# LayerNorm statistics for x batches 4 to 16 moved to per-step bn_stats/bn_aggr on VectorE, with the rectify schedule, the late split of the first two h tiles and the PE warm-up buffer reworked

A Trainium2 kernel in raw Bass, reviewed for correctness before it was run.

## The reference

~~~python
import numpy as np
import jax
import jax.numpy as jnp
def _softmax(x, axis=-1):
    return jax.nn.softmax(x, axis=axis)
def _gelu(x):
    return jax.nn.gelu(x, approximate=True)
def _silu(x):
    return jax.nn.silu(x)
def _sigmoid(x):
    return jax.nn.sigmoid(x)
def _layernorm(x, axis=-1, eps=1e-05):
    m = jnp.mean(x, axis=axis, keepdims=True)
    v = jnp.var(x, axis=axis, keepdims=True)
    return (x - m) / jnp.sqrt(v + eps)
def _scatter_add(tgt, idx, src, axis=0):
    return tgt.at[idx].add(src)
def _segment_sum(src, seg, n):
    return jax.ops.segment_sum(src, seg, n)
kernel_name = 'mk_adj_preln_d1_adj_r2_4ea8b2'
def setup_inputs(seed: int=0):
    np.random.seed(seed)
    _w = jnp.asarray
    def _rec_inputs():
        import jax
        import jax.numpy as jnp
        _gk = jax.random.key(seed)
        x = -0.0002928 + 1 * jax.random.normal(jax.random.fold_in(_gk, 1), (8192, 128), jnp.float32)
        _w = (1.0 + jnp.arange(8192, dtype=jnp.float32)) ** (-0.5)
        _w = _w / _w.mean()
        _pij = jnp.clip(0.000488281 * _w[:, None] * _w[None, :], 0.0, 1.0)
        _a = jax.random.uniform(jax.random.fold_in(_gk, 2), (8192, 8192)) < _pij
        _a = jnp.logical_or(_a, jnp.eye(8192, dtype=bool))
        _af = _a.astype(jnp.float32)
        _af = _af * jax.random.uniform(jax.random.fold_in(_gk, 3), (8192, 8192), jnp.float32, 0.05, 1)
        adj = _af
        return (x, adj)
    x, adj = _rec_inputs()
    def _L0_gnn_setup():
        import jax, jax.numpy as jnp
        import numpy as np
        N, D_IN, D_OUT = (8192, 128, 128)
        key = jax.random.key(seed)
        k1, k2, k3, k4 = jax.random.split(key, 4)
        x = jax.random.normal(k1, (N, D_IN), dtype=jnp.float32)
        adj = jax.random.uniform(k2, (N, N), dtype=jnp.float32)
        W = jax.random.normal(k3, (D_IN, D_OUT), dtype=jnp.float32) / np.sqrt(D_IN)
        b = jax.random.normal(k4, (D_OUT,), dtype=jnp.float32) * 0.01
        return {'x': x, 'adj': adj, 'W': W, 'b': b}
    _L0_gnn_all = _L0_gnn_setup()
    _L0_gnn_in = {k: v for k, v in _L0_gnn_all.items() if k in ('W', 'b')}
    del _L0_gnn_all
    return {'x': x, 'adj': adj, 'L0_gnn_W': _L0_gnn_in['W'], 'L0_gnn_b': _L0_gnn_in['b']}
def reference(x, adj, L0_gnn_W, L0_gnn_b):
    import jax
    import jax.numpy as jnp
    def _L0_gnn_ref(x, adj, W, b):
        import jax, jax.numpy as jnp
        import numpy as np
        N, D_IN, D_OUT = (8192, 128, 128)
        support = jnp.matmul(x, W)
        out = jnp.matmul(adj, support) + b
        return jax.nn.relu(out)
    h = jnp.maximum(_layernorm(x, axis=-1), 0.0)
    x = x + _L0_gnn_ref(h, adj, L0_gnn_W, L0_gnn_b)
    return x
_drawn_inputs = setup_inputs
def setup_inputs(seed=0):
    import zlib
    import numpy as np
    out = dict(_drawn_inputs(seed))
    spreads = {}
    factors = {'L0_gnn_b': 8.0}
    for name, (base, spread) in spreads.items():
        noise = np.random.default_rng([zlib.crc32(name.encode()), seed]).standard_normal(out[name].shape)
        drawn = base * np.exp(spread * noise) if base else spread * noise
        out[name] = jnp.asarray(drawn.astype(out[name].dtype))
    for name, factor in factors.items():
        out[name] = (out[name] * factor).astype(out[name].dtype)
    return out
~~~

## The kernel before

This version passed the check below.

~~~python
import itertools
from contextlib import ExitStack
import concourse.bass as bass
from concourse import mybir
P = 128
BANK = 512
N = 8192
TILES = N // P
COL_BLOCKS = N // BANK
PSUM_BANKS = 8
WIDTHS = [6, 2, 6, 2]
DEPTHS = [1, 3, 1, 3]
FIRST_BLOCK = [0, 6, 8, 14]
FIRST_BANK = [0, 6, 0, 6]
STEPS = [-(-TILES // d) for d in DEPTHS]
FIRST_STEP = [sum(STEPS[:g]) for g in range(len(WIDTHS))]
ALL_STEPS = sum(STEPS)
LAST = ALL_STEPS - 1
RAW_SLOTS, HIGH_SLOTS, LOW_SLOTS = 4, 3, 2
WIDEST = max(w * d for w, d in zip(WIDTHS, DEPTHS)) * BANK
BATCHES = [(0, 1), (1, 4)] + [(t, t + 4) for t in range(4, TILES, 4)]
SUMMED_BY_DVE = 4
EARLY = 4
FOUR_PASS = 2
NARROW_UNTIL = 24
WARMING = 8
X_SLOTS = 4
Z_SLOTS = 2
DRAIN_AT = [3, 6, 8, 11, 13, 16]
PROJECT_AFTER, FINISH_AFTER, STORE_AFTER = 1, 4, 9
OUT_SLOTS = 2
EPS = 1e-5
HALF = BANK // 2
ALU = mybir.AluOpType
ACT = mybir.ActivationFunctionType
AXIS = mybir.AxisListType
F32 = mybir.dt.float32
F32R = mybir.dt.float32r
def group_of(t):
    return max(g for g in range(len(WIDTHS)) if FIRST_STEP[g] <= t)
def depth_of(t):
    g = group_of(t)
    return min(DEPTHS[g], TILES - (t - FIRST_STEP[g]) * DEPTHS[g])
def split_of(t):
    g = group_of(t)
    if t == 0:
        return [1, 1, 2, 2]
    if g == 0:
        return [3, 3] if t < FOUR_PASS or t >= NARROW_UNTIL else [2, 2, 2]
    return [1] * WIDTHS[g] if t == LAST else [WIDTHS[g]]
def blocks_of(t, i):
    start = sum(split_of(t)[:i])
    return range(start, start + split_of(t)[i])
def columns_of(t, i):
    blocks = blocks_of(t, i)
    deep = depth_of(t) * BANK
    return slice(blocks[0] * deep, (blocks[-1] + 1) * deep)
HALVED_BEFORE = [0] * (FOUR_PASS + 1)
def halved(t, i=None):
    while len(HALVED_BEFORE) <= t:
        HALVED_BEFORE.append(HALVED_BEFORE[-1] + len(split_of(len(HALVED_BEFORE) - 1)))
    return HALVED_BEFORE[t] + (len(split_of(t)) if i is None else i + 1)
def landed(t, i):
    return 16 * len([s for s in range(t % RAW_SLOTS, t + 1, RAW_SLOTS) if i < len(split_of(s))])
def batch_at(t, phase, ahead):
    j = t // 4 + ahead
    return j if t >= FOUR_PASS and t % 4 == phase and j < len(BATCHES) else None
def mean_at(t):
    return batch_at(t, 1, 3) if t >= 5 else None
def variance_at(t):
    return batch_at(t, 3, 3) if t >= 7 else None
def rectified_at(t):
    return 2 if t == 2 else batch_at(t, 3, 2) if t >= 7 else None
def squares_at(t):
    j = batch_at(t, t % 4, 3) if t >= 6 and t % 4 in (2, 3) else None
    if j is None:
        return None
    at = BATCHES[j][0] + (t % 4 - 2) * 2
    return j, range(at, at + 2)
def x_slot(j):
    return max(j - 1, 0) % X_SLOTS
def drained_at(t, after):
    for g in range(len(WIDTHS) - 1):
        for c in range(WIDTHS[g]):
            if FIRST_STEP[g + 1] + DRAIN_AT[c] + after == t:
                return FIRST_BLOCK[g] + c
    return None
def bank_of(n):
    g = max(g for g in range(len(WIDTHS)) if FIRST_BLOCK[g] <= n)
    return FIRST_BANK[g] + n - FIRST_BLOCK[g]
def gnn_layer(nc, x_batches, x_blocks, adj_piece, W, b, out_blocks):
    with ExitStack() as ctx:
        def sb(name, shape, dt=F32):
            return ctx.enter_context(nc.sbuf_tensor(name, shape, dt))
        def sem(name):
            return ctx.enter_context(nc.semaphore(name))
        raw = sb("raw", [P, RAW_SLOTS, WIDEST])
        high = sb("high", [P, HIGH_SLOTS, WIDEST], F32R)
        low = sb("low", [P, LOW_SLOTS, WIDEST], F32R)
        h_high = sb("h_high", [P, TILES, P], F32R)
        h_low = sb("h_low", [P, TILES, P], F32R)
        x_sb = sb("x_sb", [P, X_SLOTS, BANK])
        z_sb = sb("z_sb", [P, Z_SLOTS, BANK])
        squares = sb("squares", [P, 4, P])
        neg_sum = sb("neg_sum", [P, TILES])
        neg_mean = sb("neg_mean", [P, TILES])
        sum_squares = sb("sum_squares", [P, TILES])
        var_eps = sb("var_eps", [P, TILES])
        minus_half = sb("minus_half", [P, TILES])
        rstd = sb("rstd", [P, TILES])
        warm = sb("warm", [P, P])
        unread = sb("unread", [P, 1])
        h_first = sb("h_first", [P, FOUR_PASS, P])
        stats = sb("stats", [P, BATCHES[SUMMED_BY_DVE - 1][1], 6])
        moments = sb("moments", [P, BATCHES[SUMMED_BY_DVE - 1][1], 2])
        W_sb = sb("W_sb", [P, P])
        W_high = sb("W_high", [P, P], F32R)
        W_low = sb("W_low", [P, P], F32R)
        bias = sb("bias", [P, 1])
        sum_high = sb("sum_high", [P, OUT_SLOTS, BANK], F32R)
        sum_low = sb("sum_low", [P, OUT_SLOTS, BANK], F32R)
        neg_bias = sb("neg_bias", [P, 1])
        last_sum = sb("last_sum", [P, BANK])
        banks = ctx.enter_context(nc.psum_tensor("banks", [P, PSUM_BANKS, BANK], F32))
        raw_landed = [[sem(f"raw_landed{s}_{i}") for i in range(4 if s == 0 else 3)] for s in range(RAW_SLOTS)]
        x_landed = [sem(f"x_landed{s}") for s in range(X_SLOTS)]
        x_first_landed = sem("x_first_landed")
        res_landed = [sem(f"res_landed{s}") for s in range(X_SLOTS)]
        params_landed = sem("params_landed")
        constants_ready = sem("constants_ready")
        warm_ready = sem("warm_ready")
        stats_ready = sem("stats_ready")
        moments_ready = sem("moments_ready")
        centre_ready = sem("centre_ready")
        centred = sem("centred")
        h_first_ready = sem("h_first_ready")
        early_high = sem("early_high")
        early_low = sem("early_low")
        summed = sem("summed")
        mean_ready = sem("mean_ready")
        squared = sem("squared")
        var_ready = sem("var_ready")
        rstd_ready = sem("rstd_ready")
        z_ready = sem("z_ready")
        h_high_ready = sem("h_high_ready")
        h_low_ready = sem("h_low_ready")
        W_high_ready = sem("W_high_ready")
        W_low_ready = sem("W_low_ready")
        high_ready = sem("high_ready")
        low_ready = sem("low_ready")
        high_used = sem("high_used")
        products_done = sem("products_done")
        closing_products = sem("closing_products")
        sum_high_ready = sem("sum_high_ready")
        sum_low_ready = sem("sum_low_ready")
        projected = sem("projected")
        neg_bias_ready = sem("neg_bias_ready")
        x_biased = sem("x_biased")
        last_sum_ready = sem("last_sum_ready")
        last_projected = sem("last_projected")
        output_ready = sem("output_ready")
        stored = [sem(f"stored{s}") for s in range(X_SLOTS)]
        block = ctx.enter_context(nc.Block())
        def columns(t):
            g = group_of(t)
            return WIDTHS[g] * depth_of(t) * BANK
        def x_landed_count(j):
            return 16 * len([i for i in range(1, j + 1) if x_slot(i) == x_slot(j)])
        @block.sync
        def _(sp):
            def load_x(j):
                if j == 5:
                    sp.wait_ge(centred, EARLY)
                if j > 5:
                    sp.wait_ge(z_ready, BATCHES[j - X_SLOTS][1] - EARLY)
                sp.dma_start(x_sb[:, x_slot(j), :], x_batches[j]).then_inc(x_landed[x_slot(j)], 16)
            def load_piece(t, i):
                sp.dma_start(raw[:, t % RAW_SLOTS, columns_of(t, i)], adj_piece(t, i)) \
                  .then_inc(raw_landed[t % RAW_SLOTS][i], 16)
            def load_residual(n):
                if n < X_SLOTS:
                    sp.wait_ge(z_ready, TILES - EARLY)
                else:
                    sp.wait_ge(stored[n % X_SLOTS], 16 * (n // X_SLOTS))
                sp.dma_start(x_sb[:, n % X_SLOTS, :], x_blocks[n]).then_inc(res_landed[n % X_SLOTS], 16)
            def store(n):
                sp.wait_ge(output_ready, n + 1)
                sp.dma_start(out_blocks[n], x_sb[:, n % X_SLOTS, :]).then_inc(stored[n % X_SLOTS], 16)
            sp.dma_start(x_sb[:, 0, 0:P], x_batches[0]).then_inc(x_first_landed, 16)
            for i in (0, 2, 3):
                load_piece(0, i)
            for t in range(1, ALL_STEPS):
                if t == 2:
                    load_x(3)
                if mean_at(t) is not None:
                    load_x(mean_at(t))
                if RAW_SLOTS <= t < RAW_SLOTS + FOUR_PASS:
                    sp.wait_ge(products_done, t - RAW_SLOTS + 1)
                if t >= RAW_SLOTS + FOUR_PASS:
                    sp.wait_ge(low_ready, halved(t - RAW_SLOTS))
                for i in range(len(split_of(t))):
                    load_piece(t, i)
                if t == 30:
                    sp.dma_start(W_sb[:, :], W).then_inc(params_landed, 16)
                    sp.dma_start(bias[:, :], b).then_inc(params_landed, 16)
                n = drained_at(t, 0)
                if n is not None:
                    load_residual(n)
                n = drained_at(t, STORE_AFTER)
                if n is not None:
                    store(n)
            for n in range(FIRST_BLOCK[-1], COL_BLOCKS):
                load_residual(n)
            for t in range(ALL_STEPS, ALL_STEPS + STORE_AFTER):
                n = drained_at(t, STORE_AFTER)
                if n is not None:
                    store(n)
            for n in range(FIRST_BLOCK[-1], COL_BLOCKS - 1):
                store(n)
            n = COL_BLOCKS - 1
            sp.wait_ge(output_ready, n + 1)
            sp.dma_start(out_blocks[n][:, 0:HALF], x_sb[:, n % X_SLOTS, 0:HALF]).then_inc(stored[n % X_SLOTS], 16)
            for s in range(X_SLOTS):
                sp.wait_ge(stored[s], 16 * (COL_BLOCKS // X_SLOTS + (s == n % X_SLOTS)))
        @block.gpsimd
        def _(pool):
            nc.gpsimd.memset(minus_half[:, :], -0.5).then_inc(constants_ready, 1)
            pool.wait_ge(constants_ready, 1)
            for j, (first, end) in enumerate(BATCHES):
                pool.wait_ge(var_ready, j + 1)
                nc.gpsimd.tensor_tensor(rstd[:, first:end], var_eps[:, first:end],
                                        minus_half[:, first:end], ALU.pow).then_inc(rstd_ready, 1)
                if j < 2:
                    continue
                pool.wait_ge(rstd_ready, j + 1)
                if j < SUMMED_BY_DVE:
                    pool.wait_ge(centre_ready, j + 1)
                if j == 3:
                    pool.wait_ge(h_first_ready, FOUR_PASS)
                    pool.wait_ge(early_low, EARLY - FOUR_PASS)
                if j > 3:
                    pool.wait_ge(h_low_ready, BATCHES[j - Z_SLOTS][1] - EARLY)
                for t in range(first, end):
                    cols = slice(t % 4 * P, t % 4 * P + P)
                    nc.gpsimd.tensor_scalar(z_sb[:, x_slot(j) % Z_SLOTS, cols],
                                            x_sb[:, x_slot(j), cols],
                                            neg_mean[:, t:t + 1], rstd[:, t:t + 1],
                                            ALU.add, ALU.mult).then_inc(z_ready, 1)
            pool.wait_ge(params_landed, 32)
            nc.gpsimd.tensor_scalar(neg_bias[:, :], bias[:, :], -1.0, None, ALU.mult).then_inc(neg_bias_ready, 1)
            for n in range(COL_BLOCKS):
                pool.wait_ge(res_landed[n % X_SLOTS], 16 * (n // X_SLOTS + 1))
                nc.gpsimd.tensor_scalar(x_sb[:, n % X_SLOTS, :], x_sb[:, n % X_SLOTS, :], bias[:, 0:1], None,
                                        ALU.add).then_inc(x_biased, 1)
        @block.scalar
        def _(act):
            def square(j, tiles):
                act.wait_ge(mean_ready, j - SUMMED_BY_DVE + 1)
                for t in tiles:
                    cols = slice(t % 4 * P, t % 4 * P + P)
                    before = t - BATCHES[SUMMED_BY_DVE][0]
                    if before >= 4:
                        act.wait_ge(squared, before - 3)
                    nc.scalar.activation(squares[:, before % 4, :], x_sb[:, x_slot(j), cols], ACT.Square,
                                         bias=neg_mean[:, t:t + 1],
                                         accum_out=sum_squares[:, t:t + 1]).then_inc(squared, 1)
            def rectify(j):
                first, end = BATCHES[j]
                act.wait_ge(z_ready, end - EARLY)
                nc.scalar.activation(h_high[:, first:end, :],
                                     z_sb[:, x_slot(j) % Z_SLOTS, :].rearrange("p (t d) -> p t d", d=P),
                                     ACT.Relu).then_inc(h_high_ready, 1)
            def sum_to_high(n):
                if n >= OUT_SLOTS:
                    act.wait_ge(projected, n - OUT_SLOTS + 1)
                nc.scalar.activation(sum_high[:, n % OUT_SLOTS, :], banks[:, bank_of(n), :],
                                     ACT.Copy).then_inc(sum_high_ready, 1)
            act.wait_ge(warm_ready, 1)
            nc.scalar.activation(unread[:, :], warm[:, 0:1], ACT.Square)
            act.dma_start(raw[:, 0, columns_of(0, 1)], adj_piece(0, 1)).then_inc(raw_landed[0][1], 16)
            for j in (1, 2):
                first, end = BATCHES[j]
                at = first % 4 * P
                act.dma_start(x_sb[:, x_slot(j), at:at + (end - first) * P], x_batches[j]) \
                   .then_inc(x_landed[x_slot(j)], 16)
            for t in range(FOUR_PASS, ALL_STEPS):
                if t >= HIGH_SLOTS + FOUR_PASS:
                    act.wait_ge(low_ready, halved(t - HIGH_SLOTS))
                    act.wait_ge(high_used, t - HIGH_SLOTS - FOUR_PASS + 1)
                for i in range(len(split_of(t))):
                    cols = columns_of(t, i)
                    act.wait_ge(raw_landed[t % RAW_SLOTS][i], landed(t, i))
                    nc.scalar.activation(high[:, t % HIGH_SLOTS, cols], raw[:, t % RAW_SLOTS, cols],
                                         ACT.Copy).then_inc(high_ready, 1)
                    if i == (0 if t >= NARROW_UNTIL else len(split_of(t)) - 1) and rectified_at(t) is not None:
                        rectify(rectified_at(t))
                if squares_at(t) is not None:
                    square(*squares_at(t))
                if t == 36:
                    act.wait_ge(params_landed, 32)
                    nc.scalar.activation(W_high[:, :], W_sb[:, :], ACT.Copy).then_inc(W_high_ready, 1)
                n = drained_at(t, 0)
                if n is not None:
                    act.wait_ge(products_done, FIRST_STEP[group_of(t)])
                    sum_to_high(n)
            n = COL_BLOCKS - 1
            act.wait_ge(closing_products, 1)
            sum_to_high(n - 1)
            act.wait_ge(closing_products, 2)
            for half in range(2):
                cols = slice(half * HALF, (half + 1) * HALF)
                nc.scalar.activation(last_sum[:, cols], banks[:, bank_of(n), cols],
                                     ACT.Copy).then_inc(last_sum_ready, 1)
            act.wait_ge(output_ready, n + 2)
            act.dma_start(out_blocks[n][:, HALF:BANK], x_sb[:, n % X_SLOTS, HALF:BANK]) \
               .then_inc(stored[n % X_SLOTS], 16)
        @block.vector
        def _(dve):
            def mean(j):
                first, end = BATCHES[j]
                order = j - SUMMED_BY_DVE + 1
                at = first % 4
                dve.wait_ge(x_landed[x_slot(j)], x_landed_count(j))
                nc.vector.tensor_reduce(neg_sum[:, first:end],
                                        x_sb[:, x_slot(j), at * P:(at + end - first) * P]
                                        .rearrange("p (t d) -> p t d", d=P),
                                        AXIS.X, ALU.add, negate=True).then_inc(summed, 1)
                dve.wait_ge(summed, order)
                nc.vector.tensor_scalar(neg_mean[:, first:end], neg_sum[:, first:end], 1.0 / P, None,
                                        ALU.mult).then_inc(mean_ready, 1)
            def variance(j):
                first, end = BATCHES[j]
                dve.wait_ge(squared, end - BATCHES[SUMMED_BY_DVE][0])
                nc.vector.tensor_scalar(var_eps[:, first:end], sum_squares[:, first:end], 1.0 / P, EPS,
                                        ALU.mult, ALU.add).then_inc(var_ready, 1)
            def statistics(j):
                first, end = BATCHES[j]
                if j == 0:
                    dve.wait_ge(x_first_landed, 16)
                else:
                    dve.wait_ge(x_landed[x_slot(j)], x_landed_count(j))
                for t in range(first, end):
                    cols = slice(t % 4 * P, t % 4 * P + P)
                    nc.vector.bn_stats(stats[:, t, :], x_sb[:, x_slot(j), cols]).then_inc(stats_ready, 1)
                dve.wait_ge(stats_ready, end)
                for t in range(first, end):
                    nc.vector.bn_aggr(moments[:, t, :], stats[:, t, :]).then_inc(moments_ready, 1)
                dve.wait_ge(moments_ready, end)
                nc.vector.tensor_scalar(var_eps[:, first:end], moments[:, first:end, 1], EPS, None,
                                        ALU.add).then_inc(var_ready, 1)
                nc.vector.tensor_scalar(neg_mean[:, first:end], moments[:, first:end, 0], -1.0, None,
                                        ALU.mult).then_inc(centre_ready, 1)
            def centre(t):
                cols = slice(t % 4 * P, t % 4 * P + P)
                nc.vector.tensor_scalar(z_sb[:, 0, cols], x_sb[:, 0, cols], neg_mean[:, t:t + 1], 0.0,
                                        ALU.add, ALU.max).then_inc(centred, 1)
            def whole(t):
                nc.vector.tensor_scalar(h_first[:, t, :], z_sb[:, 0, t * P:t * P + P], rstd[:, t:t + 1], None,
                                        ALU.mult).then_inc(h_first_ready, 1)
            def early_halves(t):
                cols = slice(t % 4 * P, t % 4 * P + P)
                nc.vector.tensor_scalar(h_high[:, t, :], z_sb[:, 0, cols], rstd[:, t:t + 1], None,
                                        ALU.mult).then_inc(early_high, 1)
                dve.wait_ge(early_high, t - FOUR_PASS + 1)
                nc.vector.scalar_tensor_tensor(h_low[:, t, :], z_sb[:, 0, cols], rstd[:, t:t + 1],
                                               h_high[:, t, :].bitcast(F32),
                                               ALU.mult, ALU.subtract).then_inc(early_low, 1)
            def rectified_low(j):
                first, end = BATCHES[j]
                dve.wait_ge(h_high_ready, j - 1)
                nc.vector.scalar_tensor_tensor(h_low[:, first:end, :],
                                               z_sb[:, x_slot(j) % Z_SLOTS, :]
                                               .rearrange("p (t d) -> p t d", d=P),
                                               0.0, h_high[:, first:end, :].bitcast(F32),
                                               ALU.max, ALU.subtract).then_inc(h_low_ready, end - first)
            def sum_to_low(n):
                dve.wait_ge(sum_high_ready, n + 1)
                nc.vector.tensor_tensor(sum_low[:, n % OUT_SLOTS, :], banks[:, bank_of(n), :],
                                        sum_high[:, n % OUT_SLOTS, :].bitcast(F32),
                                        ALU.subtract).then_inc(sum_low_ready, 1)
            def finish(n):
                dve.wait_ge(x_biased, n + 1)
                dve.wait_ge(projected, n + 1)
                nc.vector.scalar_tensor_tensor(x_sb[:, n % X_SLOTS, :], banks[:, bank_of(n), :], neg_bias[:, 0:1],
                                               x_sb[:, n % X_SLOTS, :], ALU.max, ALU.add) \
                  .then_inc(output_ready, 1)
            def finish_last(half):
                n = COL_BLOCKS - 1
                cols = slice(half * HALF, (half + 1) * HALF)
                dve.wait_ge(last_projected, half + 1)
                nc.vector.scalar_tensor_tensor(x_sb[:, n % X_SLOTS, cols], banks[:, half, 0:HALF],
                                               neg_bias[:, 0:1], x_sb[:, n % X_SLOTS, cols],
                                               ALU.max, ALU.add).then_inc(output_ready, 1)
            nc.vector.memset(warm[:, :], 0.0).then_inc(warm_ready, 1)
            statistics(0)
            dve.wait_ge(centre_ready, 1)
            centre(0)
            dve.wait_ge(centred, 1)
            dve.wait_ge(rstd_ready, 1)
            whole(0)
            statistics(1)
            dve.wait_ge(centre_ready, 2)
            for t in range(1, EARLY):
                centre(t)
            dve.wait_ge(centred, EARLY)
            dve.wait_ge(rstd_ready, 2)
            whole(1)
            statistics(2)
            for t in range(FOUR_PASS, EARLY):
                early_halves(t)
            statistics(3)
            for t in range(FOUR_PASS, ALL_STEPS):
                if t >= LOW_SLOTS + FOUR_PASS:
                    dve.wait_ge(products_done, t - LOW_SLOTS + 1)
                for i in range(len(split_of(t))):
                    cols = columns_of(t, i)
                    dve.wait_ge(high_ready, halved(t, i))
                    nc.vector.tensor_tensor(low[:, t % LOW_SLOTS, cols], raw[:, t % RAW_SLOTS, cols],
                                            high[:, t % HIGH_SLOTS, cols].bitcast(F32),
                                            ALU.subtract).then_inc(low_ready, 1)
                    if i == (0 if t >= NARROW_UNTIL else len(split_of(t)) - 1) and rectified_at(t) is not None:
                        rectified_low(rectified_at(t))
                if mean_at(t) is not None:
                    mean(mean_at(t))
                if variance_at(t) is not None:
                    variance(variance_at(t))
                if t == 9:
                    dve.wait_ge(h_first_ready, FOUR_PASS)
                    nc.vector.tensor_scalar(h_high[:, 0:FOUR_PASS, :], h_first[:, :, :], 1.0, None,
                                            ALU.mult).then_inc(early_high, 1)
                    dve.wait_ge(early_high, EARLY - FOUR_PASS + 1)
                    nc.vector.tensor_tensor(h_low[:, 0:FOUR_PASS, :], h_first[:, :, :],
                                            h_high[:, 0:FOUR_PASS, :].bitcast(F32),
                                            ALU.subtract).then_inc(early_low, 1)
                if t == 38:
                    dve.wait_ge(W_high_ready, 1)
                    nc.vector.tensor_tensor(W_low[:, :], W_sb[:, :], W_high[:, :].bitcast(F32),
                                            ALU.subtract).then_inc(W_low_ready, 1)
                n = drained_at(t, 0)
                if n is not None:
                    sum_to_low(n)
                n = drained_at(t, FINISH_AFTER)
                if n is not None:
                    if n == 0:
                        dve.wait_ge(neg_bias_ready, 1)
                    finish(n)
            n = COL_BLOCKS - 1
            sum_to_low(n - 1)
            finish(n - 1)
            dve.wait_ge(x_biased, n + 1)
            finish_last(0)
            finish_last(1)
        @block.tensor
        def _(pe):
            def product(t, c, k, h, tile, slot, start=False, stop=False):
                g = group_of(t)
                at = (c * depth_of(t) + k) * BANK
                return nc.tensor.matmul(banks[:, FIRST_BANK[g] + c, :],
                                        h[:, (t - FIRST_STEP[g]) * DEPTHS[g] + k, :],
                                        tile[:, slot, at:at + BANK], start=start, stop=stop)
            def high_is_there(t):
                if t < EARLY:
                    pe.wait_ge(early_high, t - FOUR_PASS + 1)
                elif t < TILES and t % 4 == 0:
                    pe.wait_ge(h_high_ready, t // 4)
            def low_is_there(t):
                if t < EARLY:
                    pe.wait_ge(early_low, t - FOUR_PASS + 1)
                elif t < TILES and t % 4 == 0:
                    pe.wait_ge(h_low_ready, t)
                elif t == TILES:
                    pe.wait_ge(early_low, EARLY - FOUR_PASS + 1)
            def project(n):
                slot = n % OUT_SLOTS
                out = banks[:, bank_of(n), :]
                if n == 0:
                    pe.wait_ge(W_low_ready, 1)
                pe.wait_ge(sum_low_ready, n + 1)
                nc.tensor.matmul(out, W_high[:, :], sum_high[:, slot, :], start=True, stop=False)
                nc.tensor.matmul(out, W_low[:, :], sum_high[:, slot, :], start=False, stop=False)
                nc.tensor.matmul(out, W_high[:, :], sum_low[:, slot, :], start=False, stop=True) \
                  .then_inc(projected, 1)
            pe.wait_ge(warm_ready, 1)
            for _ in range(WARMING):
                nc.tensor.matmul(banks[:, PSUM_BANKS - 1, 0:P], warm[:, :], warm[:, :], start=True, stop=True)
            for t in range(FOUR_PASS):
                pe.wait_ge(h_first_ready, t + 1)
                for i in range(len(split_of(t))):
                    pe.wait_ge(raw_landed[t][i], 16)
                    for c in blocks_of(t, i):
                        last = nc.tensor.matmul(banks[:, FIRST_BANK[0] + c, :], h_first[:, t, :],
                                                raw[:, t, c * BANK:(c + 1) * BANK], start=t == 0, stop=False)
                last.then_inc(products_done, 1)
            for t in range(FOUR_PASS, LAST - 1):
                g = group_of(t)
                s = t - FIRST_STEP[g]
                opens, closes = s == 0, s == STEPS[g] - 1
                depths = range(depth_of(t))
                pieces = range(len(split_of(t)))
                if opens and g >= 2:
                    pe.wait_ge(output_ready, FIRST_BLOCK[g - 1])
                def with_high(i):
                    pe.wait_ge(high_ready, halved(t, i))
                    if i == 0:
                        high_is_there(t)
                    for k in depths:
                        for c in blocks_of(t, i):
                            product(t, c, k, h_high, high, t % HIGH_SLOTS, start=opens and k == 0)
                    if i == 0:
                        low_is_there(t)
                    for k in depths:
                        for c in blocks_of(t, i):
                            last = product(t, c, k, h_low, high, t % HIGH_SLOTS)
                    if i == pieces[-1]:
                        last.then_inc(high_used, 1)
                def with_low(i):
                    pe.wait_ge(low_ready, halved(t, i))
                    for k in depths:
                        for c in blocks_of(t, i):
                            last = product(t, c, k, h_high, low, t % LOW_SLOTS,
                                           stop=closes and k == depth_of(t) - 1)
                    if i == pieces[-1]:
                        last.then_inc(products_done, 1)
                with_high(0)
                if len(pieces) == 3:
                    with_high(1)
                    with_low(0)
                    with_high(2)
                    with_low(1)
                    with_low(2)
                else:
                    with_low(0)
                    if len(pieces) == 2:
                        with_high(1)
                        with_low(1)
                n = drained_at(t, PROJECT_AFTER)
                if n is not None:
                    project(n)
            for c in range(WIDTHS[-1]):
                for t in (LAST - 1, LAST):
                    pe.wait_ge(high_ready, halved(t, c if t == LAST else None))
                    for h in (h_high, h_low):
                        for k in range(depth_of(t)):
                            product(t, c, k, h, high, t % HIGH_SLOTS)
                    pe.wait_ge(low_ready, halved(t, c if t == LAST else None))
                    for k in range(depth_of(t)):
                        last = product(t, c, k, h_high, low, t % LOW_SLOTS, stop=t == LAST and k == depth_of(t) - 1)
                last.then_inc(closing_products, 1)
            project(COL_BLOCKS - 2)
            pe.wait_ge(output_ready, FIRST_BLOCK[-1])
            for half in range(2):
                pe.wait_ge(last_sum_ready, half + 1)
                nc.tensor.matmul(banks[:, half, 0:HALF], W_sb[:, :], last_sum[:, half * HALF:(half + 1) * HALF],
                                 start=True, stop=True).then_inc(last_projected, 1)
def kernel(x, adj, L0_gnn_W, L0_gnn_b):
    import numpy as np
    import concourse.bacc as bacc
    from concourse.bass_utils import run_bass_kernel_spmd
    nc = bacc.Bacc("TRN2", target_bir_lowering=False, num_devices=1)
    x, adj = np.asarray(x), np.asarray(adj)
    tiles = x.reshape(TILES, P, P).transpose(1, 0, 2)
    arrays = {
        "x_blocks": np.ascontiguousarray(x.T.reshape(P, COL_BLOCKS, BANK).transpose(1, 0, 2)),
        "W": np.ascontiguousarray(L0_gnn_W),
        "b": np.ascontiguousarray(L0_gnn_b).reshape(P, 1),
    }
    for j, (first, end) in enumerate(BATCHES):
        arrays[f"x{j}"] = np.ascontiguousarray(tiles[:, first:end]).reshape(P, (end - first) * P)
    of = {}
    runs = [list(run) for _, run in itertools.groupby(range(ALL_STEPS),
                                                      lambda t: (group_of(t), depth_of(t), split_of(t)))]
    for run in runs:
        g, deep = group_of(run[0]), depth_of(run[0])
        k0 = (run[0] - FIRST_STEP[g]) * DEPTHS[g]
        rows = adj[FIRST_BLOCK[g] * BANK:(FIRST_BLOCK[g] + WIDTHS[g]) * BANK, k0 * P:(k0 + len(run) * deep) * P]
        rows = rows.reshape(WIDTHS[g], BANK, len(run), deep, P)
        for i in range(len(split_of(run[0]))):
            name = f"adj{run[0]}_{i}"
            blocks = blocks_of(run[0], i)
            part = rows[blocks[0]:blocks[-1] + 1].transpose(2, 4, 0, 3, 1)
            arrays[name] = np.ascontiguousarray(part).reshape(len(run), P, len(blocks) * deep * BANK)
            for at, t in enumerate(run):
                of[t, i] = name, at
    ap = {name: nc.dram_tensor(name, a.shape, F32, kind="ExternalInput").ap() for name, a in arrays.items()}
    out = nc.dram_tensor("out_blocks", (COL_BLOCKS, P, BANK), F32, kind="ExternalOutput").ap()
    gnn_layer(nc, [ap[f"x{j}"] for j in range(len(BATCHES))], ap["x_blocks"],
              lambda t, i: ap[of[t, i][0]][of[t, i][1]], ap["W"], ap["b"], out)
    result = run_bass_kernel_spmd(nc, [arrays], core_ids=[0]).results[0]["out_blocks"]
    return np.ascontiguousarray(result.transpose(0, 2, 1)).reshape(N, P)
~~~

## The change

The change takes the LayerNorm sums off ScalarE. Batches 4 to 16 now use the same `bn_stats`/`bn_aggr` path as the early ones, with one tile summed per adjacency step and the moments taken on the fourth, so ScalarE keeps the high-half copies and the rectify. Batch 3 is rectified earlier, at step 5, and the high/low split of tiles 0 and 1 moves from step 9 to step 28, since group 1 needs it only from step 64. The PE warm-up becomes two wide matmuls on a zeroed part of `last_sum`, which saves a separate buffer.

~~~diff
--- before.py
+++ after.py
@@ -18,13 +18,13 @@
 LAST = ALL_STEPS - 1
 RAW_SLOTS, HIGH_SLOTS, LOW_SLOTS = 4, 3, 2
 WIDEST = max(w * d for w, d in zip(WIDTHS, DEPTHS)) * BANK
 BATCHES = [(0, 1), (1, 4)] + [(t, t + 4) for t in range(4, TILES, 4)]
-SUMMED_BY_DVE = 4
+SUMMED_AHEAD = 4
 EARLY = 4
 FOUR_PASS = 2
 NARROW_UNTIL = 24
-WARMING = 8
+WARMING, WARM = 2, 448
 X_SLOTS = 4
 Z_SLOTS = 2
 DRAIN_AT = [3, 6, 8, 11, 13, 16]
 PROJECT_AFTER, FINISH_AFTER, STORE_AFTER = 1, 4, 9
@@ -32,9 +32,8 @@
 EPS = 1e-5
 HALF = BANK // 2
 ALU = mybir.AluOpType
 ACT = mybir.ActivationFunctionType
-AXIS = mybir.AxisListType
 F32 = mybir.dt.float32
 F32R = mybir.dt.float32r
 def group_of(t):
     return max(g for g in range(len(WIDTHS)) if FIRST_STEP[g] <= t)
@@ -61,23 +60,22 @@
         HALVED_BEFORE.append(HALVED_BEFORE[-1] + len(split_of(len(HALVED_BEFORE) - 1)))
     return HALVED_BEFORE[t] + (len(split_of(t)) if i is None else i + 1)
 def landed(t, i):
     return 16 * len([s for s in range(t % RAW_SLOTS, t + 1, RAW_SLOTS) if i < len(split_of(s))])
-def batch_at(t, phase, ahead):
-    j = t // 4 + ahead
-    return j if t >= FOUR_PASS and t % 4 == phase and j < len(BATCHES) else None
-def mean_at(t):
-    return batch_at(t, 1, 3) if t >= 5 else None
-def variance_at(t):
-    return batch_at(t, 3, 3) if t >= 7 else None
+def load_step(j):
+    return (j - 3) * 4 + 1
+def load_at(t):
+    return next((j for j in range(SUMMED_AHEAD, len(BATCHES)) if load_step(j) == t), None)
+def summed_at(t):
+    for j in range(SUMMED_AHEAD, len(BATCHES)):
+        if load_step(j) <= t < load_step(j) + 4:
+            return j, BATCHES[j][0] + t - load_step(j)
+    return None
 def rectified_at(t):
-    return 2 if t == 2 else batch_at(t, 3, 2) if t >= 7 else None
-def squares_at(t):
-    j = batch_at(t, t % 4, 3) if t >= 6 and t % 4 in (2, 3) else None
-    if j is None:
-        return None
-    at = BATCHES[j][0] + (t % 4 - 2) * 2
-    return j, range(at, at + 2)
+    if t in (2, 5):
+        return 2 if t == 2 else 3
+    j = t // 4 + 2
+    return j if t % 4 == 3 and SUMMED_AHEAD <= j < len(BATCHES) else None
 def x_slot(j):
     return max(j - 1, 0) % X_SLOTS
 def drained_at(t, after):
     for g in range(len(WIDTHS) - 1):
@@ -100,28 +98,25 @@
         h_high = sb("h_high", [P, TILES, P], F32R)
         h_low = sb("h_low", [P, TILES, P], F32R)
         x_sb = sb("x_sb", [P, X_SLOTS, BANK])
         z_sb = sb("z_sb", [P, Z_SLOTS, BANK])
-        squares = sb("squares", [P, 4, P])
-        neg_sum = sb("neg_sum", [P, TILES])
         neg_mean = sb("neg_mean", [P, TILES])
-        sum_squares = sb("sum_squares", [P, TILES])
         var_eps = sb("var_eps", [P, TILES])
         minus_half = sb("minus_half", [P, TILES])
         rstd = sb("rstd", [P, TILES])
-        warm = sb("warm", [P, P])
         unread = sb("unread", [P, 1])
         h_first = sb("h_first", [P, FOUR_PASS, P])
-        stats = sb("stats", [P, BATCHES[SUMMED_BY_DVE - 1][1], 6])
-        moments = sb("moments", [P, BATCHES[SUMMED_BY_DVE - 1][1], 2])
+        stats = sb("stats", [P, TILES, 6])
+        moments = sb("moments", [P, TILES, 2])
         W_sb = sb("W_sb", [P, P])
         W_high = sb("W_high", [P, P], F32R)
         W_low = sb("W_low", [P, P], F32R)
         bias = sb("bias", [P, 1])
         sum_high = sb("sum_high", [P, OUT_SLOTS, BANK], F32R)
         sum_low = sb("sum_low", [P, OUT_SLOTS, BANK], F32R)
         neg_bias = sb("neg_bias", [P, 1])
         last_sum = sb("last_sum", [P, BANK])
+        warm = last_sum[:, 0:WARM]
         banks = ctx.enter_context(nc.psum_tensor("banks", [P, PSUM_BANKS, BANK], F32))
         raw_landed = [[sem(f"raw_landed{s}_{i}") for i in range(4 if s == 0 else 3)] for s in range(RAW_SLOTS)]
         x_landed = [sem(f"x_landed{s}") for s in range(X_SLOTS)]
         x_first_landed = sem("x_first_landed")
@@ -135,11 +130,8 @@
         centred = sem("centred")
         h_first_ready = sem("h_first_ready")
         early_high = sem("early_high")
         early_low = sem("early_low")
-        summed = sem("summed")
-        mean_ready = sem("mean_ready")
-        squared = sem("squared")
         var_ready = sem("var_ready")
         rstd_ready = sem("rstd_ready")
         z_ready = sem("z_ready")
         h_high_ready = sem("h_high_ready")
@@ -191,10 +183,10 @@
                 load_piece(0, i)
             for t in range(1, ALL_STEPS):
                 if t == 2:
                     load_x(3)
-                if mean_at(t) is not None:
-                    load_x(mean_at(t))
+                if load_at(t) is not None:
+                    load_x(load_at(t))
                 if RAW_SLOTS <= t < RAW_SLOTS + FOUR_PASS:
                     sp.wait_ge(products_done, t - RAW_SLOTS + 1)
                 if t >= RAW_SLOTS + FOUR_PASS:
                     sp.wait_ge(low_ready, halved(t - RAW_SLOTS))
@@ -232,10 +224,9 @@
                                         minus_half[:, first:end], ALU.pow).then_inc(rstd_ready, 1)
                 if j < 2:
                     continue
                 pool.wait_ge(rstd_ready, j + 1)
-                if j < SUMMED_BY_DVE:
-                    pool.wait_ge(centre_ready, j + 1)
+                pool.wait_ge(centre_ready, j + 1)
                 if j == 3:
                     pool.wait_ge(h_first_ready, FOUR_PASS)
                     pool.wait_ge(early_low, EARLY - FOUR_PASS)
                 if j > 3:
@@ -253,18 +244,8 @@
                 nc.gpsimd.tensor_scalar(x_sb[:, n % X_SLOTS, :], x_sb[:, n % X_SLOTS, :], bias[:, 0:1], None,
                                         ALU.add).then_inc(x_biased, 1)
         @block.scalar
         def _(act):
-            def square(j, tiles):
-                act.wait_ge(mean_ready, j - SUMMED_BY_DVE + 1)
-                for t in tiles:
-                    cols = slice(t % 4 * P, t % 4 * P + P)
-                    before = t - BATCHES[SUMMED_BY_DVE][0]
-                    if before >= 4:
-                        act.wait_ge(squared, before - 3)
-                    nc.scalar.activation(squares[:, before % 4, :], x_sb[:, x_slot(j), cols], ACT.Square,
-                                         bias=neg_mean[:, t:t + 1],
-                                         accum_out=sum_squares[:, t:t + 1]).then_inc(squared, 1)
             def rectify(j):
                 first, end = BATCHES[j]
                 act.wait_ge(z_ready, end - EARLY)
                 nc.scalar.activation(h_high[:, first:end, :],
@@ -293,10 +274,8 @@
                     nc.scalar.activation(high[:, t % HIGH_SLOTS, cols], raw[:, t % RAW_SLOTS, cols],
                                          ACT.Copy).then_inc(high_ready, 1)
                     if i == (0 if t >= NARROW_UNTIL else len(split_of(t)) - 1) and rectified_at(t) is not None:
                         rectify(rectified_at(t))
-                if squares_at(t) is not None:
-                    square(*squares_at(t))
                 if t == 36:
                     act.wait_ge(params_landed, 32)
                     nc.scalar.activation(W_high[:, :], W_sb[:, :], ACT.Copy).then_inc(W_high_ready, 1)
                 n = drained_at(t, 0)
@@ -315,42 +294,30 @@
             act.dma_start(out_blocks[n][:, HALF:BANK], x_sb[:, n % X_SLOTS, HALF:BANK]) \
                .then_inc(stored[n % X_SLOTS], 16)
         @block.vector
         def _(dve):
-            def mean(j):
+            def sums_of(j, t):
+                if t == BATCHES[j][0]:
+                    if j == 0:
+                        dve.wait_ge(x_first_landed, 16)
+                    else:
+                        dve.wait_ge(x_landed[x_slot(j)], x_landed_count(j))
+                cols = slice(t % 4 * P, t % 4 * P + P)
+                nc.vector.bn_stats(stats[:, t, :], x_sb[:, x_slot(j), cols]).then_inc(stats_ready, 1)
+            def moments_of(j):
                 first, end = BATCHES[j]
-                order = j - SUMMED_BY_DVE + 1
-                at = first % 4
-                dve.wait_ge(x_landed[x_slot(j)], x_landed_count(j))
-                nc.vector.tensor_reduce(neg_sum[:, first:end],
-                                        x_sb[:, x_slot(j), at * P:(at + end - first) * P]
-                                        .rearrange("p (t d) -> p t d", d=P),
-                                        AXIS.X, ALU.add, negate=True).then_inc(summed, 1)
-                dve.wait_ge(summed, order)
-                nc.vector.tensor_scalar(neg_mean[:, first:end], neg_sum[:, first:end], 1.0 / P, None,
-                                        ALU.mult).then_inc(mean_ready, 1)
-            def variance(j):
-                first, end = BATCHES[j]
-                dve.wait_ge(squared, end - BATCHES[SUMMED_BY_DVE][0])
-                nc.vector.tensor_scalar(var_eps[:, first:end], sum_squares[:, first:end], 1.0 / P, EPS,
-                                        ALU.mult, ALU.add).then_inc(var_ready, 1)
-            def statistics(j):
-                first, end = BATCHES[j]
-                if j == 0:
-                    dve.wait_ge(x_first_landed, 16)
-                else:
-                    dve.wait_ge(x_landed[x_slot(j)], x_landed_count(j))
-                for t in range(first, end):
-                    cols = slice(t % 4 * P, t % 4 * P + P)
-                    nc.vector.bn_stats(stats[:, t, :], x_sb[:, x_slot(j), cols]).then_inc(stats_ready, 1)
                 dve.wait_ge(stats_ready, end)
                 for t in range(first, end):
                     nc.vector.bn_aggr(moments[:, t, :], stats[:, t, :]).then_inc(moments_ready, 1)
                 dve.wait_ge(moments_ready, end)
                 nc.vector.tensor_scalar(var_eps[:, first:end], moments[:, first:end, 1], EPS, None,
                                         ALU.add).then_inc(var_ready, 1)
                 nc.vector.tensor_scalar(neg_mean[:, first:end], moments[:, first:end, 0], -1.0, None,
                                         ALU.mult).then_inc(centre_ready, 1)
+            def statistics(j):
+                for t in range(*BATCHES[j]):
+                    sums_of(j, t)
+                moments_of(j)
             def centre(t):
                 cols = slice(t % 4 * P, t % 4 * P + P)
                 nc.vector.tensor_scalar(z_sb[:, 0, cols], x_sb[:, 0, cols], neg_mean[:, t:t + 1], 0.0,
                                         ALU.add, ALU.max).then_inc(centred, 1)
@@ -390,9 +357,10 @@
                 dve.wait_ge(last_projected, half + 1)
                 nc.vector.scalar_tensor_tensor(x_sb[:, n % X_SLOTS, cols], banks[:, half, 0:HALF],
                                                neg_bias[:, 0:1], x_sb[:, n % X_SLOTS, cols],
                                                ALU.max, ALU.add).then_inc(output_ready, 1)
-            nc.vector.memset(warm[:, :], 0.0).then_inc(warm_ready, 1)
+            for cols in (slice(0, P), slice(P, WARM)):
+                nc.vector.memset(warm[:, cols], 0.0).then_inc(warm_ready, 1)
             statistics(0)
             dve.wait_ge(centre_ready, 1)
             centre(0)
             dve.wait_ge(centred, 1)
@@ -419,13 +387,14 @@
                                             high[:, t % HIGH_SLOTS, cols].bitcast(F32),
                                             ALU.subtract).then_inc(low_ready, 1)
                     if i == (0 if t >= NARROW_UNTIL else len(split_of(t)) - 1) and rectified_at(t) is not None:
                         rectified_low(rectified_at(t))
-                if mean_at(t) is not None:
-                    mean(mean_at(t))
-                if variance_at(t) is not None:
-                    variance(variance_at(t))
-                if t == 9:
+                if summed_at(t) is not None:
+                    j, tile = summed_at(t)
+                    sums_of(j, tile)
+                    if tile == BATCHES[j][1] - 1:
+                        moments_of(j)
+                if t == 28:
                     dve.wait_ge(h_first_ready, FOUR_PASS)
                     nc.vector.tensor_scalar(h_high[:, 0:FOUR_PASS, :], h_first[:, :, :], 1.0, None,
                                             ALU.mult).then_inc(early_high, 1)
                     dve.wait_ge(early_high, EARLY - FOUR_PASS + 1)
@@ -479,11 +448,11 @@
                 nc.tensor.matmul(out, W_high[:, :], sum_high[:, slot, :], start=True, stop=False)
                 nc.tensor.matmul(out, W_low[:, :], sum_high[:, slot, :], start=False, stop=False)
                 nc.tensor.matmul(out, W_high[:, :], sum_low[:, slot, :], start=False, stop=True) \
                   .then_inc(projected, 1)
-            pe.wait_ge(warm_ready, 1)
+            pe.wait_ge(warm_ready, 2)
             for _ in range(WARMING):
-                nc.tensor.matmul(banks[:, PSUM_BANKS - 1, 0:P], warm[:, :], warm[:, :], start=True, stop=True)
+                nc.tensor.matmul(banks[:, PSUM_BANKS - 1, 0:WARM], warm[:, 0:P], warm[:, :], start=True, stop=True)
             for t in range(FOUR_PASS):
                 pe.wait_ge(h_first_ready, t + 1)
                 for i in range(len(split_of(t))):
                     pe.wait_ge(raw_landed[t][i], 16)
~~~

## The check

The check is the build for the chip, then a run in the instruction-level simulator with its race detector on. The run must end, and the outputs must be finite and agree with the reference within bounds. The ways it can end:

A. it passes
B. a data race: two accesses to the same memory (SBUF, PSUM or DRAM) that nothing orders, a PSUM bank conflict among them
C. a semaphore race: a wait that different increments can meet, or an increment or clear that is not ordered with a wait and can change what the wait sees
D. deadlock or hang: instructions wait on each other for ever, whether the build finds the cycle, the simulator stops, or the run times out
E. NaN or inf turns up in an output or on the way
F. wrong values: finite, but they differ from the reference by more than the check allows
G. a read of memory that was never written or still holds another tile's data, or an access out of bounds
H. the build refuses the kernel: no space, an operand or instruction that the hardware rules do not allow, or a check of the builder such as low-precision accumulation
I. the chip stops the program with an error

## The review, before the run

**Schedule tables.** `load_step(j)` gives 5, 9, …, 53 for j = 4..16, the same steps at which the old `mean_at` loaded. `summed_at` covers steps 5..56. Batch 4 gets tiles 12..15 at steps 5..8, and batch 16 gets tiles 60..63 at steps 53..56. `rectified_at` yields 2 at t=2, 3 at t=5, and 4..16 at t=11..59. Step 7 would give j=3, which `SUMMED_AHEAD <= j` excludes. Each batch is rectified once and in order, so `h_high_ready >= j - 1` and `h_low_ready` in fours still match.

**Semaphore counts.**
- `stats_ready` and `moments_ready` rise by one per tile in order, so `wait_ge(stats_ready, end)` is exact.
- `var_ready` and `centre_ready` rise once per batch. Pool's `j + 1` waits are met for every j, including the now unconditional `pool.wait_ge(centre_ready, j + 1)`.

**x_sb reuse.** `load_x(j)` for j > 5 waits on `z_ready` of batch j-4. Pool wrote that z only after `centre_ready`, which follows DVE's wait on `stats_ready`. The `bn_stats` reads are therefore finished before the DMA overwrites the slot. Batch 4 uses the fresh slot 3, and batch 5 waits for `centred`. The residual loads wait for `z_ready` 60, which covers every batch.

**z_sb reuse.** Batch 3 uses slot 0 and Pool waits for `h_first_ready` 2 and `early_low` 2. Later batches wait for `h_low_ready` of batch j-2, and that follows ScalarE's read through `h_high_ready`.

**Deadlock.** ScalarE's rectify(j) at step 4j-5 needs DVE's moments from step 4j-8.
- That DVE step needs `products_done` only through PE step 4j-10, whose h belongs to batch j-2, rectified at step 4j-13.
- The x load is issued at SP step 4j-11.
- For j=3 at step 5, `statistics(3)` runs before DVE's loop, so Pool can finish z without any later step.
- PE needs batch 4 at step 12, and rectify runs at step 11.
- At DVE step 5 the x wait is met by SP's step 5, where `load_x` comes before the `products_done` wait.

**Tiles 0 and 1 at t == 28.** Group 0 uses `h_first` for them, so `h_high[:, 0:2]` is first read at PE step 64. `high_is_there(64)` has no wait of its own. DVE waits for `early_high` 3 before going on, and its later `low_ready` increments are waited on by PE many times before step 64. `h_low` is covered by `early_low` 3 at `t == TILES`.

**Warm-up in last_sum.** This place deserves the least trust.
- Two memsets cover 0:128 and 128:448. PE waits for 2; ScalarE reads only column 0 after 1. Both increments come from DVE in order, the same pattern as `last_sum_ready`.
- ScalarE rewrites `last_sum` only after `closing_products` 2. That signal follows the warm-up matmuls in PE order and, through PE's wait, both memsets.
- ScalarE's own dummy read carries no increment. It precedes the final write on the same in-order engine, with many high_ready/low_ready round trips between them.
- Both halves of `last_sum` are fully rewritten before the last projection reads them.
- 448 fp32 columns fit one 2 KiB PSUM bank. Bank 7 is next used with `start` at step 64, by PE itself.

**Space and names.** `stats` grows to 1.5 KiB and `moments` to 0.5 KiB per partition. `squares` (2 KiB), `warm`, `neg_sum` and `sum_squares` go, so the total of about 199 KiB is below the earlier version. No use remains of `AXIS`, `SUMMED_BY_DVE`, `batch_at`, `mean_ready` or `squared`. Slicing an access pattern again, as `warm[:, cols]` does, already occurs in `out_blocks[n][:, 0:HALF]`.

**Numerics.** Mean and variance come from the path already proven on tiles 0..11. The moments columns 0 and 1 are read as before, and `EPS` is added once. `stats` and `moments` are written tile by tile before they are read.

Chances: A 90%, B 4%, C 1%, D 2%, E 0.5%, F 1%, G 0.5%, H 1%, I 0%.

Forecast: A

## The result

The version passed the check. It also gave the right result on a Trainium2 chip.

## Why

The changed tables, waits and buffers agree at each risky place. The version passed the simulator with its race detector on, and it gave the right result on the chip. The slips named below are worked out from the code; none was run.

**Statistics against the rectify schedule.** In `rectified_at`, `j = t // 4 + 2` at `t % 4 == 3` puts batch 4 at step 11. `summed_at` gives that batch's four tiles to steps 5 to 8, so `moments_of(4)` runs at step 8. In VectorE's order the moments come first and `rectified_low(4)` comes later, and PE first needs the batch at step 12.

With `+ 3`, batch 4 would be rectified at step 7. VectorE would then stand at `dve.wait_ge(h_high_ready, j - 1)`, ahead of its own step 8. ScalarE would wait for `z_ready` and Pool for `var_ready`, which only that later VectorE step raises. That is a deadlock. Batch 3 can sit at step 5 because `statistics(3)` stands before VectorE's loop.

**Counts.** `dve.wait_ge(stats_ready, end)` is exact because every tile now adds one increment, in tile order from 0 to 63. `var_ready` and `centre_ready` rise once per batch. Pool's `pool.wait_ge(centre_ready, j + 1)` must hold for all j from 2, since `neg_mean` now always comes after `var_eps` in `moments_of`. Under the old `if j < SUMMED_BY_DVE` guard, batches 4 to 16 could have read `neg_mean` with nothing ordering the read.

**Reuse of x_sb.** `sp.wait_ge(z_ready, BATCHES[j - X_SLOTS][1] - EARLY)` orders the new load after Pool's reads of the old batch. Pool's reads follow `centre_ready`, which follows VectorE's wait on `stats_ready`. The `bn_stats` reads are therefore finished too, although `load_x` has no wait on a VectorE semaphore for j above 5.

**The split of tiles 0 and 1 at `t == 28`.** PE first reads `h_high[:, 0:2]` at step 64, and `high_is_there(64)` waits for nothing. The order comes from `dve.wait_ge(early_high, EARLY - FOUR_PASS + 1)` followed by VectorE's later `low_ready` increments, which PE waits on through step 63. Step 62 is the last place that gives this cover. At step 63 the split would stand after the last `low_ready` increment PE has waited for, and the high read would be unordered. `h_low` has its own wait at `t == TILES`.

**`warm` inside `last_sum`.** Two memsets fill columns 0 to 447 and each raises `warm_ready`. `pe.wait_ge(warm_ready, 2)` covers both. A wait left at 1 would let the warm-up matmuls read columns 128 to 447 with no order against the second memset.

ScalarE reads column 0 after the first memset only, and that memset covers it. ScalarE writes `last_sum` only after `act.wait_ge(closing_products, 2)`. PE raises that count after the warm-up matmuls and after its own wait for both memsets. The 448 fp32 columns fit one bank, and bank 7 next receives a group opened with `start`.

**Numerics.** Batches 4 to 16 now take the instruction path that batches 0 to 3 used in the version before, which passed. Moments columns 0 and 1 feed the same two `tensor_scalar` lines.

**Not settled.** No run isolates any one of these changes. The evidence shows neither how much timing slack each has nor whether the version is faster.

## On a chip

The Trainium skill's page "VectorE: DVE Perf Modes" says that a same-engine read after a write can be stale without a semaphore. The code waits on `stats_ready`, `moments_ready` and `early_high` before those reads, and the chip run shown gave the right result. Speed and behaviour over many repeated runs rest on nothing shown.

## The review in hindsight

The forecast of A was right. The deciding step was the deadlock count: "ScalarE's rectify(j) at step 4j-5 needs DVE's moments from step 4j-8", followed by the check that this VectorE step needs PE only through step 4j-10, whose batch the review put at rectify step 4j-13. Moving the sums off ScalarE changed which engine holds the statistics, and that step followed this chain and found no engine waiting for something later in its own order.

The review also found the indirect cover for tiles 0 and 1: "`high_is_there(64)` has no wait of its own". It named VectorE's wait for `early_high` 3 and PE's many waits on `low_ready` before step 64, and did not state the limit, which is step 62. At step 28 the conclusion holds either way.

The place it trusted least, the warm-up buffer, was closed by the wait for 2 and by `closing_products`. One slip stands in the deadlock count: 4j-13 gives steps 3 and 7 for j = 4 and 5, but batches 2 and 3 are rectified at steps 2 and 5. Both are earlier, so the conclusion holds.

## What to carry to other kernels

When work moves from one engine to another inside a step schedule, place each producer and each wait in the code order of its own engine, and check that no engine waits for something that depends on a later line of its own. When the reader of a late producer's data has no wait of its own for it, find the last step at which another semaphore still covers it. When one buffer is laid over another, check that each reader waits for every part of the fill that it reads, and that the next writer is ordered after every reader and every part of the fill.
